# A change to a kernel

A Trainium2 kernel in raw Bass. Each change is traced through the code before it is run; then its result is given, and at the end why.

## The inputs

From the reference program:

~~~python
kernel_name = 'mk_cond_resid_d2_seqx_r2_ee6db1'
~~~

The reference program's inputs, by name, type and shape:

~~~text
x: float32 [32, 128, 512]
cond_64: float32 [32, 64]
fside_16xSxS_0: float32 [16, 128, 128]
mask_BxS_bk0: bool [32, 128]
L0_cond_wt: float32 [8, 512]
L0_cond_wg: float32 [8, 64]
L0_cond_w_gate: float32 [8, 512, 256]
L0_cond_w_up: float32 [8, 512, 256]
L0_cond_w_down: float32 [8, 256, 512]
L0_cond_sw_gate: float32 [512, 512]
L0_cond_sw_up: float32 [512, 512]
L0_cond_sw_down: float32 [512, 512]
L1_cond_g_in: float32 [512]
L1_cond_null_attn_bias: float32 [16]
L1_cond_Wq: float32 [512, 1024]
L1_cond_Wkv: float32 [512, 128]
L1_cond_Wo: float32 [1024, 512]
L1_cond_g_out: float32 [512]
~~~

## The kernel

This version passes the check below. Parts that the changes do not touch are left out, as marked.

~~~python
from contextlib import ExitStack
import concourse.bass as bass
from concourse import mybir
ALU = mybir.AluOpType
ACT = mybir.ActivationFunctionType
AX = mybir.AxisListType
F32 = mybir.dt.float32
F32R = mybir.dt.float32r
BF16 = mybir.dt.bfloat16
I32 = mybir.dt.int32
U8 = mybir.dt.uint8
P = 128
NEG = -1.0e38
# ... lines 14 to 16 left out
def since(eng, sem, count):
    if isinstance(count, int) and count <= 0:
        return
    eng.wait_ge(sem, count)
# ... lines 21 to 28 left out
def split3(pe, out, stat, mov, start, stop):
    (sh, sl), (mh, ml) = stat, mov
    pe.matmul(out, sh, mh, start=start, stop=False)
    pe.matmul(out, sh, ml, start=False, stop=False)
    return pe.matmul(out, sl, mh, start=False, stop=stop)
def moe_attention(nc, x, cond, fside, mask, wt, wg, w_gate, w_up, w_down, sw_gate, sw_up, sw_down,
                  g_in, null_bias, wq, wkv, wo, g_out, out):
    NB, S, H = x.shape
    E, _, M = w_gate.shape
    G = cond.shape[1]
# ... lines 39 to 44 stand in the diff
    MAXT = NT // P
    EARLY = 12
    AHEAD = NB - 2 * EARLY
# ... lines 48 to 53 stand in the diff
    ctx = ExitStack()
    arena = ctx.enter_context(nc.sbuf_tensor("arena", [P, (end - base) // 32 * 32 - 64], U8))
    cursor = {}
    def region(name, at):
        cursor[name] = [at, at]
    def sb(where, name, shape, dt):
        size = {F32: 4, F32R: 4, I32: 4, BF16: 2, U8: 1}[dt]
        for d in shape[1:]:
            size *= d
        t = nc.alloc_sbuf_tensor_at(name, shape, dt, offset=cursor[where][1])
        cursor[where][1] += (size + 31) // 32 * 32
        assert cursor[where][1] <= end, (name, cursor[where][1] - end)
        return t
# ... lines 67 to 71 left out
    region("shared", base + EXPERT_BYTES)
    region("work", base + EXPERT_BYTES + SHARED_BYTES)
    region("route", base + EXPERT_BYTES + SHARED_BYTES + WORK_BYTES)
    region("tiny", base + EXPERT_BYTES + SHARED_BYTES + WORK_BYTES + ROUTE_BYTES)
    region("attn_a", cursor["experts"][0])
# ... lines 77 to 99 stand in the diff
    ones_f = sb("route", "ones_f", [NB, P], F32)
    tok = sb("tiny", "tok", [P, NB], F32)
    rank8 = sb("route", "rank8", [P, E], F32)
    steps128 = sb("route", "steps128", [P, MAXT - 1], F32)
    slots = sb("route", "slots", [P, NSLOT], F32)
    zeros = sb("tiny", "zeros", [P, P], F32)
    wt_row = sb("route", "wt_row", [E, H], F32)
    wg_row = sb("route", "wg_row", [E, G], F32)
    cond_row = sb("route", "cond_row", [NB, G], F32)
    wtT = sb("route", "wtT", [P, KC, E], F32)
    wgT = sb("route", "wgT", [G, E], F32)
    condT = sb("route", "condT", [G, NB], F32)
    glog = sb("route", "glog", [NB, E], F32)
    gdiag = sb("route", "gdiag", [NB, NB, E], F32)
    r = {k: sb("route", "r_" + k, [P, NB, E], F32) for k in ("logit", "oh1", "oh2", "a", "b")}
    picks = sb("route", "picks", [P, NB, E], BF16)
    c = {k: sb("tiny", "c_" + k, [P, NB], F32) for k in ("max1", "max2", "t", "sum", "w1", "w2", "p")}
    small = {k: sb("route", "s_" + k, [P, E], F32) for k in ("n", "tiles", "ends", "base", "z")}
    many = sb("route", "many", [P, E, MAXT - 1], F32)
# ... lines 119 to 127 stand in the diff
    NH = null_bias.shape[0]
    D = G
    QC = NH * D // P
    KW = 2 * D + D + NH
    woh, wol = (sb("attn_a", f"wo_{half}", [P, QC, H], F32R) for half in "hl")
# ... lines 133 to 140 left out
    wq_raw = sb("wq_raw", "wq_raw", [P, 2, NH * D], F32)
    vzh, vzl = (sb("attn_w", f"vz_{half}", [P, 4, 4, D], F32R) for half in "hl")
# ... lines 143 to 147 left out
    kzh, kzl = (sb("attn_b", f"kz_{half}", [P, 2, 2, 2, P], F32R) for half in "hl")
# ... lines 149 to 153 left out
    bias = sb("attn_c", "bias", [P, NH, P], F32)
    null_tmp = sb("prep", "null_tmp", [P, NH * D], F32)
    gout = sb("attn_c", "gout", [P, H], F32)
    wox = sb("attn_c", "wox", [P, H], F32R)
    ident_b = sb("tiny", "ident_b", [P, P], BF16)
    mask_in = sb("prep", "mask_in", [NB, P // 4], I32)
    mneg = sb("tiny", "mneg", [P, P], BF16)
    gin = sb("prep", "gin", [P, KC], F32)
    gin8 = sb("prep", "gin8", [P, KC], F32)
    nkb = sb("prep", "nkb", [P, D], F32)
    nvc = sb("tiny", "nvc", [P, 1], F32)
    nbb = sb("tiny", "nbb", [P, NH], F32)
    SEL = 3 * 32
    region("nvsel", cursor["attn_b"][0] + 16 * 1024)
    nvsel = sb("nvsel", "nvsel", [P, QC * SEL], F32)
    wnull = sb("prep", "wnull", [P, KC, NH], F32)
    wkv_raw = sb("prep", "wkv_raw", [P, KC, 2 * D], F32)
    nln = sb("tiny", "nln", [P, 4, NH], F32)
    a16 = {k: sb("tiny", "a_" + k, [P, NH], F32) for k in ("max", "negm", "shift", "sum", "p0", "tot", "rs")}
    p0pad = sb("attn_w", "p0pad", [P, P], F32)
    p0T = sb("attn_w", "p0T", [P, P], F32R)
    ln = {k: sb("tiny", "ln_" + k, [P, n], F32) for k, n in (("st", 6), ("mv", 2), ("ve", 1), ("rs", 1))}
    fl = {k: sb("tiny", "fl_" + k, [P, n], F32) for k, n in (("st", 6), ("mv", 2), ("ve", 1), ("rs", 1))}
    half_neg = sb("tiny", "half_neg", [P, 1], F32)
    eps = sb("tiny", "eps", [P, 1], F32)
    spare = sb("tiny", "spare", [1, 6], F32)
    cur_y = sb("tiny", "cur_y", [P, 4, 2], I32)
    assert cursor["attn_c"][1] <= cursor["tiny"][0] and cursor["prep"][1] <= prep_end
    x1_dram = nc.dram_tensor("x1_dram", (NT, H), F32, kind="Internal").ap()
    ps = [ctx.enter_context(nc.psum_tensor(f"bank{j}", [P, 512], F32)) for j in range(8)]
    T_, H_, L_, D_ = ps[0], ps[1], ps[2], ps[3]
    GB, UB = ps[4:6], ps[6:8]
    names = {}
    def sem(name):
        names[name] = ctx.enter_context(nc.semaphore(name))
        return names[name]
    consts = sem("consts_written")
    small_in = sem("small_inputs_in")
    raw_in = [sem(f"shared_raw_in{j}") for j in range(3)]
# ... lines 193 to 198 stand in the diff
    raw_ok, lg = sem("early_xT_copied"), sem("early_logits_done")
    route_v, picks_ok, ranks_ok = sem("route_step"), sem("picks_ready"), sem("ranks_done")
# ... lines 201 to 206 left out
    sg, lk, hd = sem("gate_scaled"), sem("leaky_done"), sem("hidden_done")
    ht, hhi, hlo = sem("h_turned"), sem("hT_high"), sem("hT_low")
# ... lines 209 to 220 stand in the diff
    null_s, wn_ok = sem("null_step"), sem("null_weights_ready")
    wk_hi, wk_lo = sem("wk_high"), sem("wk_low")
# ... lines 223 to 237 left out
    def at(i, s, d):
        return i + (s + d) // 4, (s + d) % 4
# ... lines 240 to 242 left out
    ORDER = (("x", "v", "k", "q0", "q1", "p0"), ("x", "v", "q2", "q3", "p0"))
    def event(i, s, what):
# ... lines 245 to 247 left out
        done = [(t, w) for t in range(4) for w in ORDER[t % 2] if 4 * i + t + ahead.get(w, 2) < NB]
        return FIRST + 22 * i + done.index((s, what))
    def bank_of(i, s, what):
        return event(i if isinstance(i, int) else 0, s, what) % 2
# ... lines 252 to 258 stand in the diff
        sp.wait_ge(wk_lo, KC)
        sp.dma_start(gout[:], g_out.rearrange("(a h) -> a h", a=1).to_broadcast([P, H])).then_inc(wo_in, 16)
        def load_mix(i, s):
# ... lines 262 to 266 left out
            sp.dma_start(x1[:, par, :], mix_dram[bass.ts(b, P), :]).then_inc(z_in[par], 16)
        def store_x1(i, s):
# ... lines 269 to 272 left out
            sp.dma_start(x1_dram[bass.ts(b, P), :], x1[:, par, :]).then_inc(x1_out[par], 16)
        def load_resid(i, s):
# ... lines 275 to 277 left out
            sp.dma_start(resid[:, par, :], x1_dram[bass.ts(b, P), :]).then_inc(rb_in[par], 16)
        def store_out(i, s):
# ... lines 280 to 283 left out
            sp.dma_start(out[bass.ds(b, 1)].rearrange("a s h -> (a s) h"), ob[:, par, :]).then_inc(o_out[par], 16)
        load_mix(0, 0)
        load_mix(0, 1)
# ... lines 287 to 292 stand in the diff
        for s in range(2, 4):
            store_x1(0, s)
        def slot(i, s):
            load_mix(*at(i, s, 4))
            load_resid(i, s)
            store_x1(*at(i, s, 4))
            store_out(*at(i, s, -1))
        quads(sp, NB, slot)
        store_out(NB // 4 - 1, 3)
# ... lines 302 to 317 stand in the diff
        pl.wait_ge(edn, NSLOT)
        pl.wait_ge(eyc, NSLOT)
        for j in range(2):
            pl.wait_ge(ys_out[j], 16 * (NSLOT // 2))
        def gather(i, s):
# ... lines 323 to 325 left out
            if isinstance(b, int) and b >= 2 or not isinstance(b, int):
# ... lines 327 to 330 left out
                else:
                    pl.wait_ge(pj, event(*at(i, s, -5), "x") + 1)
# ... lines 333 to 346 left out
        def normal(i, s, hf):
# ... lines 348 to 350 left out
            pl.tensor_tensor(prob[:, hs, :], prob[:, hs, :],
                             a16["rs"][:, hs].unsqueeze(2).to_broadcast([P, NH // 2, P]), ALU.mult).then_inc(norm_ok, 1)
        def finish(i, s):
# ... lines 354 to 357 left out
            pl.tensor_tensor(fl["ve"][:], fl["mv"][:, 1:2], eps[:], ALU.add).then_inc(f_ve, 1)
# ... lines 359 to 361 left out
            pl.tensor_tensor(ob[:, par, :], ob[:, par, :], gout[:], ALU.mult).then_inc(f_g, 1)
            pl.wait_ge(f_g, b + 1)
            pl.wait_ge(rb_in[par], 8 * (b - par) + 16)
# ... lines 365 to 377 stand in the diff
            scale_in(*at(i, s, 4))
            normal(i, s, 1)
            finish(*at(i, s, -1))
        quads(pl, NB, slot)
        finish(NB // 4 - 1, 3)
    def wq_high(act, k):
# ... lines 384 to 386 left out
        act.wait_ge(wq_in[k % 2], 16 * (k // 2 + 1))
        act.activation(wqh[:, k, :], wq_raw[:, k % 2, :], ACT.Copy, scale=gin8[:, k:k + 1]).then_inc(wq_hi, 1)
# ... lines 389 to 391 left out
        act.wait_ge(null_s, 2 * k + 2)
        act.activation(wkh[:, k, 3 * D:KW], wnull[:, k, :], ACT.Copy).then_inc(wk_hi, 1)
# ... lines 394 to 420 left out
    SB = ps[0:4]
    OB = ps[4:6]
# ... lines 423 to 427 left out
    def evacuate(eng, kind):
        mine, done = (pj_hi, pj) if kind == "h" else (pj_lo, pj_hi)
# ... lines 430 to 437 left out
        def v(i, s, m, par):
# ... lines 439 to 441 left out
            if kind == "l":
                ins = eng.scalar_tensor_tensor(nln[:, s, :], src[:, D:D + NH], -1.0, nbb[:], ALU.mult, ALU.subtract)
            ins.then_inc(mine, 1)
        def k(i, s, m, par):
            src, q = bank(m, par), (s // 2) % 2
            for j in range(2):
                rows = slice(j * D, (j + 1) * D)
# ... lines 449 to 451 left out
        def q(i, s, m, par, c):
            src, pr = bank(m, par), (s // 2) % 2
            halves(eng, kind, qTh[:, pr, 2 * c:2 * c + 2, :], qTl[:, pr, 2 * c:2 * c + 2, :],
                   src[:].rearrange("p (c n) -> p c n", c=2)).then_inc(mine, 1)
        def p0(i, s, m, par):
            src, rows = bank(m, par), slice(0, P) if kind == "h" else slice(32, 64)
            halves(eng, kind, p0T[rows, :], p0T[rows, :], src[rows, 0:P]).then_inc(mine, 1)
# ... lines 459 to 465 stand in the diff
            act.wait_ge(shift_ok, 2 * b + hf + 1)
            for h in range(hf * NH // 2, (hf + 1) * NH // 2):
                if h % (NH // 2) == NH // 4:
# ... lines 469 to 473 left out
        def pv(i, s):
# ... lines 475 to 477 left out
            for m in range(2):
# ... lines 479 to 482 left out
                act.activation(oTh[:, cs, :], OB[m][:].rearrange("p (c n) -> p c n", c=QC // 2), ACT.Copy).then_inc(pv_hi, 1)
        def turned(i, s):
            b = 4 * i + s
            for n in range(4):
                act.wait_ge(pt_d, 4 * b + n + 1)
                since(act, pv_d, 2 * b)
                act.activation(pTh[:, 4 * n:4 * n + 4, :], SB[n][:].rearrange("p (h n) -> p h n", h=4), ACT.Copy).then_inc(pt_hi, 1)
        def split_wo(n):
# ... lines 491 to 493 left out
            cs = slice(2 * (n - 3), 2 * (n - 2))
# ... lines 495 to 501 stand in the diff
            exps(i, s, 0)
            projections(i, s, "v", v=v)
            pv(*at(i, s, -1))
# ... lines 505 to 525 left out
    def projections(i, s, which, **make):
        for what in ORDER[s % 2]:
            kind = what[0]
# ... lines 529 to 536 left out
    def attention_vector(dve):
# ... lines 538 to 612 left out
        def out_norm(i, s):
# ... lines 614 to 618 left out
            dve.tensor_scalar(ob[:, par, :], OB[0][:], fl["mv"][:, 0:1], fl["rs"][:, 0:1],
                              ALU.subtract, ALU.mult).then_inc(f_n, 1)
# ... lines 621 to 624 left out
                   SB[n][:].rearrange("p (h n) -> p h n", h=4)).then_inc(pt_lo, 1)
# ... lines 626 to 632 stand in the diff
            if n >= 3:
                dve.wait_ge(wo_hi, n - 2)
                cs = slice(2 * (n - 3), 2 * (n - 2))
# ... lines 636 to 641 stand in the diff
            scores(i, s, 0)
# ... lines 643 to 663 left out
    def attention_tensor(pe):
# ... lines 665 to 667 left out
        def x(i, s, m, par):
# ... lines 669 to 671 left out
            for kk in range(KC):
                mm = pe.transpose(dst[:, kk * P:(kk + 1) * P], y1[:, j, kk * P:(kk + 1) * P], ident[:])
            mm.then_inc(pj, 1)
        def v(i, s, m, par):
# ... lines 676 to 678 left out
            for kk in range(KC):
                mm = split3(pe, dst[:, 0:D + NH], (xnh[:, q_, kk, cols], xnl[:, q_, kk, cols]),
                            (wkh[:, kk, 2 * D:KW], wkl[:, kk, 2 * D:KW]), kk == 0, kk == KC - 1)
            mm.then_inc(pj, 1)
        def columns(dst, w, q_):
            for kk in range(KC):
                mm = split3(pe, dst, (w[0][:, kk, :], w[1][:, kk, :]), (xnh[:, q_, kk, :], xnl[:, q_, kk, :]),
# ... lines 686 to 690 left out
        def q(i, s, m, par, cc):
            dst = bank(m, par)
            for j in range(2):
                cols = slice((2 * cc + j) * P, (2 * cc + j + 1) * P)
                mm = columns(dst[:, j * 2 * P:(j + 1) * 2 * P], (wqh[:, :, cols], wql[:, :, cols]), (s // 2) % 2)
            mm.then_inc(pj, 1)
        def scores(i, s):
# ... lines 698 to 705 left out
            for n in range(4):
# ... lines 707 to 709 left out
                for cc in (2 * n, 2 * n + 1):
                    mm = split3(pe, SB[n][:, (cc % 2) * 2 * P:(cc % 2 + 1) * 2 * P],
# ... lines 712 to 715 left out
        def turn_probs(i, s):
            b = 4 * i + s
            for n in range(4):
                if n % 2 == 0:
                    pe.wait_ge(norm_ok, 2 * b + n // 2 + 1)
                for h in range(4 * n, 4 * n + 4):
                    mm = pe.transpose(SB[n][:, (h % 4) * P:(h % 4 + 1) * P], prob[:, h, :], ident[:])
# ... lines 723 to 727 left out
        def pv(i, s):
# ... lines 729 to 731 left out
            for m in range(2):
# ... lines 733 to 736 left out
                for j in range(2):
                    hs = slice(8 * m + j, 8 * m + 8, 2)
                    mm = split3(pe, OB[m][:], (vzh[:, s, 2 * j:2 * j + 2, :].rearrange("p a d -> p (a d)"),
# ... lines 740 to 742 left out
        def out_projection(i, s):
# ... lines 744 to 753 left out
            pe.matmul(OB[0][:], p0T[:], wox[:], start=False, stop=True).then_inc(wo_d, 1)
        pe.wait_ge(wq_lo, KC)
# ... lines 756 to 760 left out
        for cc in range(QC):
            mm = pe.matmul(SB[0][0:SEL, :], nvsel[:, cc * SEL:(cc + 1) * SEL], wo_raw[:, cc, :],
                           start=(cc == 0), stop=(cc == QC - 1))
        mm.then_inc(nvw_done, 1)
        def slot(i, s):
            scores(i, s)
            projections(i, s, "x", x=x)
            pv(*at(i, s, -1))
            projections(i, s, "vkq", v=v, k=k, q=q)
            out_projection(*at(i, s, -1))
            turn_probs(i, s)
# ... lines 772 to 777 stand in the diff
        with eng.Fori(1, EARLY // 4) as i:
# ... lines 779 to 790 left out
    def _(pl):
        pl.memset(ident[:], 0.0).then_inc(consts, 1)
        pl.memset(below[:], 1.0).then_inc(consts, 1)
# ... lines 794 to 799 stand in the diff
        pl.affine_select(out=below[:], in_=below[:], compare_op=ALU.is_gt, fill=0.0, base=0,
                         pattern=[[1, P]], channel_multiplier=-1).then_inc(consts, 1)
        exact = dict(allow_small_or_imprecise_dtypes=True)
        pl.iota(tok[:], pattern=[[P, NB]], base=0, channel_multiplier=1, **exact).then_inc(consts, 1)
        pl.iota(rank8[:], pattern=[[-1, E]], base=E, channel_multiplier=0, **exact).then_inc(consts, 1)
        pl.iota(steps128[:], pattern=[[P, MAXT - 1]], base=P, channel_multiplier=0, **exact).then_inc(consts, 1)
        pl.iota(slots[:], pattern=[[1, NSLOT]], base=0, channel_multiplier=0, **exact).then_inc(consts, 1)
# ... lines 807 to 820 left out
        def gather(i, s):
# ... lines 822 to 832 left out
            pl.indirect_dma_start(xb[:, s, :], None, x_flat,
                                  bass.IndirectOffsetOnAxis(ap=cur_idx[:, s, :], axis=0)).then_inc(gath[s], 16)
# ... lines 835 to 837 left out
    def _(sp):
# ... lines 839 to 841 left out
        def load_late(m):
            since(sp, et, m - 1)
            sp.dma_start(xe[:, m % 2, :], x[EARLY + m]).then_inc(xe_in[m % 2], 16)
# ... lines 845 to 848 left out
        for m in range(2, AHEAD + 2):
# ... lines 850 to 855 stand in the diff
            sp.dma_start(mix_dram[bass.ts(t, P), :], mixb[:, s % 2, :]).then_inc(mix_out[s % 2], 16)
            if not (isinstance(i, int) and i == NB // 4 - 1):
                sp.dma_start(xb[:, s, :], x[bass.ds(t + 4, 1)].rearrange("a s h -> (a s) h")).then_inc(x_in[s], 16)
        for t in range(EARLY):
# ... lines 860 to 868 stand in the diff
                for q in range(4):
                    sp.wait_ge(scat[q], 2 * 16 * NB // 4)
# ... lines 871 to 877 stand in the diff
                sp.dma_start(nvc[j * D:(j + 1) * D, :], cond[1:2, :].rearrange("a d -> d a")).then_inc(a_small, 16)
        sp.dma_start(nkb[:], cond[0:1, :].to_broadcast([P, D])).then_inc(a_small, 16)
        sp.dma_start(nbb[:], null_bias.rearrange("(a h) -> a h", a=1).to_broadcast([P, NH])).then_inc(a_small, 16)
        sp.dma_start(mask_in[:], mask).then_inc(a_small, 16)
# ... lines 882 to 903 stand in the diff
        attention_sync(sp)
    @block.scalar
    def _(act):
        for j, w in enumerate((sw_gate, sw_up, sw_down)):
            act.dma_start(raw[j][:], w.rearrange("(k p) n -> p k n", p=P)).then_inc(raw_in[j], 16)
        def late_copy(m, bank, buf, read):
            act.wait_ge(et, m + 1)
            since(act, elg, read)
            act.activation(xT0[:, buf], bank[:].rearrange("p (k n) -> p k n", k=KC), ACT.Copy).then_inc(ec, 1)
        for m in range(AHEAD):
            late_copy(m, (T_, D_)[m % 2], m % 2, m - 1)
            if m % 2 and m // 2 < 3:
                act.wait_ge(raw_in[m // 2], 16)
                act.activation(sh_w[m // 2][0][:], raw[m // 2][:], ACT.Copy).then_inc(sh_hi, 1)
        def xhigh(n, par):
            since(act, xt, n + 1)
            since(act, ud, n - 1)
            act.activation(xTh[:, par], T_[:].rearrange("p (k n) -> p k n", k=KC), ACT.Copy).then_inc(xhi, 1)
        def raw_copy(n):
# ... lines 923 to 928 stand in the diff
            if early:
# ... lines 930 to 935 stand in the diff
            if early:
                late_copy(AHEAD + n, T_, 1, AHEAD + n)
# ... lines 938 to 943 stand in the diff
            since(act, ht, n + 1)
            since(act, dd, n)
# ... lines 946 to 956 stand in the diff
                act.activation(c["t"][:], c["p"][:], ACT.Exp).then_inc(exp_ok, 1)
# ... lines 958 to 962 left out
        hhigh(NB - 1)
# ... lines 964 to 970 stand in the diff
                excopy(n + 1, 1 - par)
# ... lines 972 to 978 stand in the diff
            since(act, edn, n + 1)
            if isinstance(n, int) and n < 2:
                act.wait_ge(mix_out[par], 16 * (NB // 2))
            else:
                act.wait_ge(ys_out[par], 8 * (n - par))
            act.activation(yb[:, par, :], UB[par][:], ACT.Copy).then_inc(eyc, 1)
        excopy(0, 0)
        for s in range(4):
            step2(0, s)
        for k in range(KC):
# ... lines 989 to 998 stand in the diff
        dve.wait_ge(prep_t, 1)
# ... lines 1000 to 1002 left out
        count = [0]
        def link(ins):
            ins.then_inc(route_v, 1)
            count[0] += 1
            dve.wait_ge(route_v, count[0])
# ... lines 1008 to 1012 left out
        dve.wait_ge(consts, N_CONST)
# ... lines 1014 to 1045 left out
        def hlow(n):
# ... lines 1047 to 1049 left out
            dve.tensor_tensor(hTl[:], H_[:].rearrange("p (k n) -> p k n", k=KC), hTh[:].bitcast(F32),
                              ALU.subtract).then_inc(hlo, 1)
        def leaky(n, par):
            since(dve, sg, n + 1)
            dve.tensor_tensor(act_h[:, par, :], act_h[:, par, :], GB[par][:], ALU.max).then_inc(lk, 1)
        def hidden(n, par):
            since(dve, ud, n + 1)
            since(dve, lk, n + 1)
            dve.tensor_tensor(act_h[:, par, :], act_h[:, par, :], UB[par][:], ALU.mult).then_inc(hd, 1)
        def mix(n, par, slot):
            if isinstance(n, int) and n < 0:
                return
            since(dve, dd, n + 1)
# ... lines 1063 to 1076 stand in the diff
            link(dve.reciprocal(c["sum"][:], c["sum"][:]))
            link(dve.tensor_tensor(c["w2"][:], c["t"][:], c["sum"][:], ALU.mult))
            link(dve.scalar_tensor_tensor(c["p"][:], c["sum"][:], TINY, c["w2"][:], ALU.add, ALU.add))
            link(dve.reciprocal(c["p"][:], c["p"][:]))
# ... lines 1081 to 1095 left out
            link(dve.tensor_tensor_scan(small["ends"][:], small["tiles"][:], small["z"][:], 0.0, ALU.add, ALU.add))
            link(dve.tensor_tensor(small["base"][:], small["ends"][:], small["tiles"][:], ALU.subtract))
            link(dve.tensor_scalar(small["base"][:], small["base"][:], float(P), None, ALU.mult))
        def slots_of_tokens():
            link(dve.tensor_tensor(tb, tb, ta, ALU.subtract))
            link(dve.tensor_tensor(ta, tb, over_t(small["base"][:]), ALU.add))
            link(dve.tensor_tensor(tb, ta, L_[:, 0:NB * E].rearrange("p (t e) -> p t e", e=E), ALU.add))
            for k, oh in enumerate((oh1, oh2)):
# ... lines 1104 to 1108 left out
                else:
                    link(step)
# ... lines 1111 to 1118 stand in the diff
            if t == EARLY:
                first_pick()
            if t == EARLY + 1:
# ... lines 1122 to 1127 left out
            if t == NB - 2:
                dve.wait_ge(ids_T, 1)
                dve.tensor_copy(idx[:], L_[:, 0:NSLOT]).then_inc(idx_ok, 1)
        shared_steps(dve, step1, after1)
# ... lines 1132 to 1150 stand in the diff
            with dve.Fori(1 + 4 * k, 5 + 4 * k) as i:
                for s in range(4):
                    step2(i, s)
# ... lines 1154 to 1160 stand in the diff
        pe.wait_ge(consts, N_CONST)
        pe.wait_ge(small_in, 16 * N_SMALL)
# ... lines 1163 to 1167 left out
        def late_turn(m, par, bank):
            pe.wait_ge(xe_in[par], 8 * (m - par) + 16)
            for k in range(KC):
                mm = pe.transpose(bank[:, k * P:(k + 1) * P], xe[:, par, k * P:(k + 1) * P], ident[:])
            mm.then_inc(et, 1)
        def logits(t, buf, done):
            o = L_[:, bass.ds(t * E, E)]
            for k in range(KC):
                mm = pe.matmul(o, xT0[:, buf, k, :], wtT[:, k, :], start=(k == 0), stop=(k == KC - 1))
            mm.then_inc(done, 1)
# ... lines 1178 to 1191 left out
        def turn(i, s, early):
# ... lines 1193 to 1200 left out
            for k in range(KC):
                mm = pe.transpose(T_[:, k * P:(k + 1) * P], xb[:, s, k * P:(k + 1) * P], ident[:])
            mm.then_inc(xt, 1)
        def turn_h(n, par):
# ... lines 1205 to 1208 left out
            for k in range(KC):
                mm = pe.transpose(H_[:, k * P:(k + 1) * P], act_h[:, par, k * P:(k + 1) * P], ident[:])
            mm.then_inc(ht, 1)
        def project(bank, par, w):
            for k in range(KC):
                mm = split3(pe, bank[:], (xTh[:, par, k], xTl[:, par, k]), (w[0][:, k], w[1][:, k]),
                            k == 0, k == KC - 1)
            return mm
        def down(n):
# ... lines 1218 to 1221 left out
            for k in range(KC):
                mm = split3(pe, D_[:], (hTh[:, k], hTl[:, k]), (sh_w[2][0][:, k], sh_w[2][1][:, k]),
# ... lines 1224 to 1246 left out
        def after1(t):
# ... lines 1248 to 1252 left out
            if t == NB - 2:
                pe.wait_ge(ids_row_in, 16)
                pe.transpose(L_[:, 0:NSLOT], id_row[:], ident[0:NSLOT, 0:NSLOT]).then_inc(ids_T, 1)
# ... lines 1256 to 1258 left out
        def eturn(i, s):
# ... lines 1260 to 1262 left out
            for k in range(KC):
                mm = pe.transpose(T_[:, k * P:(k + 1) * P], xb[:, s, k * P:(k + 1) * P], ident[:])
            mm.then_inc(ext, 1)
        def eturn_h(n, par):
            if isinstance(n, int) and n < 0:
                return
            since(pe, ehd, n + 1)
            since(pe, ehc, n)
# ... lines 1271 to 1305 stand in the diff
        turn_h(NB - 1, (NB - 1) % 2)
        down(NB - 1)
# ... lines 1308 to 1318 left out
def kernel(x, cond_64, fside_16xSxS_0, mask_BxS_bk0, L0_cond_wt, L0_cond_wg, L0_cond_w_gate, L0_cond_w_up,
# ... lines 1320 to 1331 left out
    ins = [nc.dram_tensor(f"in_{name}_dram", a.shape, mybir.dt.from_np(a.dtype), kind="ExternalInput").ap()
# ... lines 1333 to 1338 left out
~~~

## The check

Each version is built for the chip and then run in the instruction-level simulator with its race detector on. The run must end, and the outputs must be finite and agree with the reference within bounds. A version can fail by a data race, a semaphore race, a deadlock, NaN or inf, wrong values, a read of memory that it has not written, or a refusal by the build. The simulator fills memory that was never written with NaN and refuses most reads of bytes that still belong to an earlier tile.

## Change 1, to the kernel above

~~~diff
--- before.py
+++ after.py
@@ -39,6 +39,8 @@
     SM = sw_gate.shape[1]
     KC = H // P
     MC = M // P
+    ROW = 2 * M
+    assert H == ROW
     NT = NB * S
     NSLOT = 2 * NT // P + E
     NSLOT = (NSLOT + 3) // 4 * 4
@@ -48,6 +50,8 @@
     x_flat = x.rearrange("b s h -> (b s) h")
     mix_dram = nc.dram_tensor("mix_dram", (NT, H), F32, kind="Internal").ap()
     ids_dram = nc.dram_tensor("ids_dram", (NSLOT * P, 1), F32, kind="Internal").ap()
+    PAIRS = E * (KC + MC) // 2
+    lo_dram = nc.dram_tensor("lo_dram", (PAIRS, P, 2 * ROW), F32, kind="Internal").ap()
     ys_dram = nc.dram_tensor("ys_dram", (NSLOT * P, H), F32, kind="Internal").ap()
     base = (nc.sbuf_base + 31) // 32 * 32
     end = nc.sbuf_usable_end
@@ -77,23 +81,28 @@
     region("attn_w", cursor["shared"][0])
     region("attn_b", cursor["work"][0])
     region("attn_c", cursor["route"][0])
-    wgu = sb("experts", "wgu", [P, E, KC, 2 * M], F32)
-    wdn = sb("experts", "wdn", [P, E, MC, H], F32)
+    ex_w = sb("experts", "ex_w", [P, E, KC + MC, ROW], F32R)
     raw = [sb("stage", f"raw{j}", [P, KC, SM], F32) for j in range(3)]
     sh_w = [[sb("shared", f"sw{j}{half}", [P, KC, SM], F32R) for half in "hl"] for j in range(3)]
     xb = sb("work", "xb", [P, 4, H], F32)
-    xT0 = sb("work", "xT0", [P, 2, KC, P], F32)
-    region("prep", cursor["work"][1])
     xTh = sb("work", "xTh", [P, 2, KC, P], F32R)
     xTl = sb("work", "xTl", [P, 2, KC, P], F32R)
+    region("prep", cursor["work"][1])
     act_h = sb("work", "act_h", [P, 2, SM], F32)
     hTh = sb("work", "hTh", [P, KC, P], F32R)
     hTl = sb("work", "hTl", [P, KC, P], F32R)
     prep_end = cursor["work"][1]
     mixb = sb("work", "mixb", [P, 2, H], F32)
     eact = sb("work", "eact", [P, 2, M], F32)
-    ehT = sb("work", "ehT", [P, 2, MC, P], F32)
+    ehTh = sb("work", "ehTh", [P, MC, P], F32R)
+    ehTl = sb("work", "ehTl", [P, MC, P], F32R)
+    region("ex_lo", cursor["work"][1])
+    ex_lo = sb("ex_lo", "ex_lo", [P, 2, KC + MC, ROW], F32R)
+    xT0 = sb("work", "xT0", [P, 2, KC, P], F32)
     xe = sb("work", "xe", [P, 2, H], F32)
+    region("split", cursor["route"][0])
+    ex_high = sb("split", "ex_high", [P, 2 * ROW], F32R)
+    ex_low = sb("split", "ex_low", [P, 2, 2 * ROW], F32R)
     ident = sb("tiny", "ident", [P, P], F32)
     below = sb("route", "below", [P, P], BF16)
     ones_b = sb("route", "ones_b", [P, P], BF16)
@@ -119,9 +128,13 @@
     per_slot = sb("route", "per_slot", [P, NSLOT, E - 1], F32)
     pos = sb("tiny", "pos", [P, NB, 2], I32)
     e_of_slot = sb("tiny", "e_of_slot", [P, 4 + NSLOT], I32)
+    low_of_slot = sb("tiny", "low_of_slot", [P, 4 + NSLOT], I32)
+    tile_ends = sb("tiny", "tile_ends", [P, E], I32)
+    signs = sb("tiny", "signs", [P, E - 1], F32)
     cur_pos = sb("tiny", "cur_pos", [P, 4, 2], I32)
     cur_tok = sb("tiny", "cur_tok", [P, 4, 1], F32)
-    id_row = sb("tiny", "id_row", [NSLOT, P], F32)
+    region("id_row", cursor["ex_lo"][1])
+    id_row = sb("id_row", "id_row", [NSLOT, P], F32)
     idx = sb("tiny", "idx", [P, NSLOT], I32)
     cur_idx = sb("tiny", "cur_idx", [P, 4, 1], I32)
     yb = mixb
@@ -193,6 +206,9 @@
     sh_hi, sh_lo = sem("shared_high_split"), sem("shared_low_split")
     prep_t, prep_c = sem("router_weights_turned"), sem("router_weights_copied")
     experts_in = sem("expert_weights_in")
+    wh, wl, wc = sem("expert_high_made"), sem("expert_low_made"), sem("expert_high_buffer_free")
+    low_out = [sem(f"expert_low_stored{s}") for s in range(2)]
+    low_in = sem("expert_low_in")
     x_in = [sem(f"x_tile_in{s}") for s in range(4)]
     xe_in = [sem(f"late_tile_in{s}") for s in range(2)]
     et, ec, elg = sem("late_turned"), sem("late_copied"), sem("late_logits_done")
@@ -209,12 +225,13 @@
     mixed = sem("mix_ready")
     mix_out = [sem(f"mix_stored{s}") for s in range(2)]
     gath = [sem(f"gathered{s}") for s in range(4)]
-    ext, exc = sem("e_x_turned"), sem("e_xT_copied")
+    ext, exh, exc = sem("e_x_turned"), sem("e_xT_high"), sem("e_xT_low")
     egu, esg, elk, ehd = sem("e_gate_up_done"), sem("e_gate_scaled"), sem("e_leaky_done"), sem("e_hidden_done")
-    eht, ehc, edn, eyc = sem("e_h_turned"), sem("e_hT_copied"), sem("e_down_done"), sem("e_y_copied")
+    eht, ehh, ehc, edn, eyc = sem("e_h_turned"), sem("e_hT_high"), sem("e_hT_low"), sem("e_down_done"), sem("e_y_copied")
     ys_out = [sem(f"ys_stored{s}") for s in range(2)]
-    N_FILLS, N_CONST = 5, 11
+    N_FILLS, N_CONST = 7, 13
     N_SMALL = 3
+    bias_ok = sem("bias_masked")
     a_small, bias_in, wq_in, wo_in = sem("attn_small_in"), sem("bias_in"), [sem("wq_in0"), sem("wq_in1")], sem("wo_in")
     a_const, g8_ok = sem("attn_consts"), sem("gain_scaled")
     wq_hi, wq_lo = sem("wq_high"), sem("wq_low")
@@ -252,7 +269,7 @@
     def wait_apart(eng, sem, count, word):
         eng.wait_ge(sem, count)
         eng.memset(spare[:, word:word + 1], 0.0)
-    N_ASMALL = 7
+    N_ASMALL, N_ACONST = 7, 9
     def attention_sync(sp):
         sp.wait_ge(edn, NSLOT)
         sp.wait_ge(null_s, 2 * KC)
@@ -287,6 +304,7 @@
         for j in range(2):
             sp.wait_ge(y_in[j], 32)
         sp.dma_start(wo_raw[:], wo.rearrange("(c p) n -> p c n", p=P)).then_inc(wo_in, 16)
+        sp.dma_start(bias[:], fside.rearrange("h i j -> i h j")).then_inc(bias_in, 16)
         for s in range(2):
             store_x1(0, s)
             load_mix(0, s + 2)
@@ -302,16 +320,13 @@
         for j in range(2):
             sp.wait_ge(o_out[j], 16 * (NB // 2))
     def attention_gpsimd(pl):
-        pl.wait_ge(bias_in, 16)
-        pl.affine_select(out=bias[:], in_=bias[:], compare_op=ALU.is_ge, fill=NEG, base=0,
-                         pattern=[[0, NH], [-1, P]], channel_multiplier=1).then_inc(a_const, 1)
         pl.memset(half_neg[:], -0.5).then_inc(a_const, 1)
         pl.memset(eps[:], EPS).then_inc(a_const, 1)
         pl.tensor_copy(ident_b[:], ident[:]).then_inc(a_const, 1)
         pl.wait_ge(wq_lo, KC)
         pl.wait_ge(wk_lo, KC)
         pl.wait_ge(null_s, 2 * KC)
-        for z in (vzh, vzl, wox, p0pad):
+        for z in (vzh, vzl, p0pad):
             pl.memset(z[:].bitcast(F32), 0.0).then_inc(a_const, 1)
         pl.tensor_copy(cur_y[:], pos[:, 0:4, :])
         pl.drain()
@@ -365,13 +380,16 @@
             pl.tensor_tensor(ob[:, par, :], ob[:, par, :], resid[:, par, :], ALU.add).then_inc(f_o, 1)
         for s in range(2):
             gather(0, s)
-        for z in (kzh, kzl):
+        for z in (kzh, kzl, wox):
             pl.memset(z[:].bitcast(F32), 0.0).then_inc(a_const, 1)
-        pl.wait_ge(a_const, 10)
+        pl.wait_ge(a_const, N_ACONST)
         for s in range(4):
             scale_in(0, s)
             if s < 2:
                 gather(0, s + 2)
+        pl.wait_ge(bias_in, 16)
+        pl.affine_select(out=bias[:], in_=bias[:], compare_op=ALU.is_ge, fill=NEG, base=0,
+                         pattern=[[0, NH], [-1, P]], channel_multiplier=1).then_inc(bias_ok, 1)
         def slot(i, s):
             gather(*at(i, s, 4))
             normal(i, s, 0)
@@ -459,7 +477,7 @@
         return x, v, k, q, p0
     def attention_scalar(act):
         act.wait_ge(edn, NSLOT)
-        act.wait_ge(a_const, 10)
+        act.wait_ge(a_const, N_ACONST)
         x, v, k, q, p0 = evacuate(act, "h")
         def exps(i, s, hf, halfway=lambda: None):
             b = 4 * i + s
@@ -495,7 +513,7 @@
             act.activation(woh[:, cs, :], wo_raw[:, cs, :], ACT.Copy).then_inc(wo_hi, 1)
         first(x, v, k, q, split_wo)
         act.wait_ge(nvw_done, 1)
-        act.wait_ge(a_const, 10)
+        act.wait_ge(a_const, N_ACONST)
         act.activation(wox[0:SEL, :], SB[0][0:SEL, :], ACT.Copy).then_inc(wox_hi, 1)
         def slot(i, s):
             projections(i, s, "x", x=x)
@@ -626,7 +644,7 @@
         for s in range(2):
             norm_in(0, s)
             norm_apply(0, s)
-        dve.wait_ge(a_const, 10)
+        dve.wait_ge(a_const, N_ACONST)
         def between(n):
             if n < 4:
                 (norm_apply if n % 2 else norm_in)(0, 2 + n // 2)
@@ -636,6 +654,7 @@
                 dve.tensor_tensor(wol[:, cs, :], wo_raw[:, cs, :], woh[:, cs, :].bitcast(F32),
                                   ALU.subtract).then_inc(wo_lo, 1)
         first(x, v, k, q, between)
+        dve.wait_ge(bias_ok, 1)
         dve.wait_ge(wox_hi, 1)
         dve.tensor_tensor(wox[64:SEL, :], SB[0][64:SEL, :], wox[64:SEL, :].bitcast(F32), ALU.subtract).then_inc(wox_lo, 1)
         def slot(i, s):
@@ -772,6 +791,10 @@
         quads(pe, NB, slot)
         pv(NB // 4 - 1, 3)
         out_projection(NB // 4 - 1, 3)
+    assert PAIRS == 2 * (NB - 4 - EARLY - 4)
+    ex_rows = ex_w[:].rearrange("p e (a b) n -> p (e a) (b n)", b=2)
+    def pair(i, s, u):
+        return 8 * (i - (EARLY // 4 + 1)) + 2 * s + u
     def shared_steps(eng, step, after=lambda t: None):
         for s in range(4):
             step(0, s, True)
@@ -794,6 +817,8 @@
         pl.memset(ones_b[:], 1.0).then_inc(consts, 1)
         pl.memset(ones_f[:], 1.0).then_inc(consts, 1)
         pl.memset(zeros[:], 0.0).then_inc(consts, 1)
+        pl.memset(signs[:, 0:E - 1:2], 1.0).then_inc(consts, 1)
+        pl.memset(signs[:, 1:E - 1:2], -1.0).then_inc(consts, 1)
         pl.wait_ge(consts, N_FILLS)
         pl.affine_select(out=ident[:], in_=ident[:], compare_op=ALU.not_equal, fill=1.0, base=0,
                          pattern=[[-1, P]], channel_multiplier=1).then_inc(consts, 1)
@@ -850,6 +875,10 @@
             load_late(m)
         sp.wait_ge(consts, N_CONST)
         sp.dma_start(ids_dram.rearrange("(a b) o -> a (b o)", b=P), zeros[0:NSLOT, :]).then_inc(ids_zero, 16)
+        def load_low(e):
+            n = PAIRS // E
+            sp.dma_start(ex_lo[:, e % 2].bitcast(F32).rearrange("p (a b) n -> p a (b n)", b=2),
+                         lo_dram[n * e:n * (e + 1)].rearrange("a p n -> p a n")).then_inc(low_in, 16)
         def store_mix(i, s):
             t = 4 * i + s
             sp.wait_ge(mixed, t + 1)
@@ -860,9 +889,19 @@
             store_mix(t // 4, t % 4)
             if AHEAD + 2 + t < NB - EARLY:
                 load_late(AHEAD + 2 + t)
-        with sp.Fori(EARLY // 4, NB // 4 - 1) as i:
+        for s in range(3):
+            store_mix(EARLY // 4, s)
+        with sp.Fori(EARLY // 4 + 1, NB // 4 - 1) as i:
             for s in range(4):
-                store_mix(i, s)
+                for u in range(2):
+                    q = pair(i, s, u)
+                    sp.wait_ge(wl, q + 1)
+                    sp.dma_start(lo_dram[bass.ds(q, 1)].rearrange("a p n -> (a p) n"), ex_low[:, u, :].bitcast(F32)).then_inc(low_out[u], 16)
+                store_mix(*at(i, s, -1))
+        store_mix(NB // 4 - 2, 3)
+        for u in range(2):
+            sp.wait_ge(low_out[u], 16 * PAIRS // 2)
+        load_low(0)
         for s in range(4):
             store_mix(NB // 4 - 1, s)
             if s == 0:
@@ -871,7 +910,6 @@
                 sp.dma_start(id_row[:], ids_dram.rearrange("(a b) o -> a (b o)", b=P)).then_inc(ids_row_in, 16)
         sp.wait_ge(idx_ok, 1)
         sp.wait_ge(dd, NB)
-        sp.dma_start(bias[:], fside.rearrange("h i j -> i h j")).then_inc(bias_in, 16)
         with nc.allow_non_contiguous_dma(reason="columns of a few hundred elements"):
             sp.dma_start(gin[:], g_in.rearrange("(k p) -> p k", p=P)).then_inc(a_small, 16)
             for j in range(2):
@@ -882,22 +920,14 @@
         sp.dma_start(wkv_raw[:], wkv.rearrange("(k p) n -> p k n", p=P)).then_inc(a_small, 16)
         for k in range(2):
             sp.dma_start(wq_raw[:, k, :], wq[k * P:(k + 1) * P, :]).then_inc(wq_in[k], 16)
-        def store_y(i, s):
-            n = 4 * i + s
-            sp.wait_ge(eyc, n + 1)
-            sp.dma_start(ys_dram[bass.ts(n, P), :], yb[:, s % 2, :]).then_inc(ys_out[s % 2], 16)
-        for s in range(4):
-            store_y(0, s)
-        for k in range(KC):
-            with sp.Fori(1 + 4 * k, 5 + 4 * k) as i:
-                for s in range(4):
-                    store_y(i, s)
-            if k < 2:
-                sp.wait_ge(wq_hi, k + 1)
-                sp.wait_ge(null_s, 2 * (k + 1))
-                sp.dma_start(wq_raw[:, k, :], wq[(k + 2) * P:(k + 3) * P, :]).then_inc(wq_in[k], 16)
-        for s in range(4):
-            store_y(NSLOT // 4 - 1, s)
+        for e in range(1, E):
+            sp.wait_ge(low_in, 16 * e)
+            if e >= 2:
+                done = sp.value_load(tile_ends[0:1, e - 2:e - 1], min_val=1, max_val=NSLOT)
+                sp.wait_ge(edn, done)
+            else:
+                sp.wait_ge(wc, PAIRS + 1)
+            load_low(e)
         for s in range(2):
             sp.wait_ge(mix_out[s], 16 * (NB // 2))
             sp.wait_ge(ys_out[s], 16 * (NSLOT // 2))
@@ -923,6 +953,13 @@
             since(act, xt, n + 1)
             since(act, lg, n)
             act.activation(xT0[:, 0], T_[:].rearrange("p (k n) -> p k n", k=KC), ACT.Copy).then_inc(raw_ok, 1)
+        def split_high(i, s, u):
+            if isinstance(i, int):
+                return
+            q = pair(i, s, u)
+            act.wait_ge(wc, q + 1)
+            act.activation(ex_high[:], ex_rows[:, bass.ds(q, 1), :].bitcast(F32).rearrange("p a n -> p (a n)"),
+                           ACT.Copy).then_inc(wh, 1)
         def step1(i, s, early):
             n, par = 4 * i + s, s % 2
             last = isinstance(i, int) and n == NB - 1
@@ -930,6 +967,8 @@
                 raw_copy(n + 1)
             if not last:
                 xhigh(n + 1, 1 - par)
+            if not early:
+                split_high(i, s, 0)
             since(act, gd, n + 1)
             since(act, ht, n - 1)
             act.activation(act_h[:, par, :], GB[par][:], ACT.Copy, scale=LEAK).then_inc(sg, 1)
@@ -938,6 +977,8 @@
                 if isinstance(i, int):
                     load_expert(n)
             hhigh(n - 1)
+            if not early:
+                split_high(i, s, 1)
         def hhigh(n):
             if isinstance(n, int) and n < 0:
                 return
@@ -946,11 +987,15 @@
             act.activation(hTh[:], H_[:].rearrange("p (k n) -> p k n", k=KC), ACT.Copy).then_inc(hhi, 1)
         def load_expert(e):
             for j, w in enumerate((w_gate, w_up)):
-                act.dma_start(wgu[:, e, :, j * M:(j + 1) * M], w[e].rearrange("(k p) m -> p k m", p=P)).then_inc(experts_in, 16)
-            act.dma_start(wdn[:, e], w_down[e].rearrange("(k p) n -> p k n", p=P)).then_inc(experts_in, 16)
+                act.dma_start(ex_w[:, e, 0:KC, j * M:(j + 1) * M].bitcast(F32),
+                              w[e].rearrange("(k p) m -> p k m", p=P)).then_inc(experts_in, 16)
+            act.dma_start(ex_w[:, e, KC:, :].bitcast(F32), w_down[e].rearrange("(k p) n -> p k n", p=P)).then_inc(experts_in, 16)
         def after1(t):
-            if t < EARLY + 4:
-                load_expert(4 + t - EARLY)
+            if t < EARLY + 2:
+                load_expert(4 + 2 * (t - EARLY))
+                load_expert(5 + 2 * (t - EARLY))
+            if t == EARLY + 3:
+                act.wait_ge(experts_in, 16 * 3 * E)
             if t == EARLY + 2:
                 act.wait_ge(soft_ok, 1)
                 act.activation(r["a"][:], r["b"][:], ACT.Exp).then_inc(exp_ok, 1)
@@ -964,7 +1009,7 @@
         def excopy(n, par):
             since(act, ext, n + 1)
             since(act, egu, n - 1)
-            act.activation(xT0[:, par], T_[:].rearrange("p (k n) -> p k n", k=KC), ACT.Copy).then_inc(exc, 1)
+            act.activation(xTh[:, par], T_[:].rearrange("p (k n) -> p k n", k=KC), ACT.Copy).then_inc(exh, 1)
         def step2(i, s):
             n, par = 4 * i + s, s % 2
             if not (isinstance(i, int) and n == NSLOT - 1):
@@ -972,7 +1017,20 @@
             since(act, egu, n + 1)
             since(act, eht, n - 1)
             act.activation(eact[:, par, :], GB[par][:, 0:M], ACT.Copy, scale=LEAK).then_inc(esg, 1)
+            ehhigh(n - 1)
             ycopy(n - 1, 1 - par)
+            store_y(n - 2, par)
+        def ehhigh(n):
+            if isinstance(n, int) and n < 0:
+                return
+            since(act, eht, n + 1)
+            since(act, edn, n)
+            act.activation(ehTh[:], H_[:, 0:M].rearrange("p (k n) -> p k n", k=MC), ACT.Copy).then_inc(ehh, 1)
+        def store_y(n, par):
+            if isinstance(n, int) and n < 0:
+                return
+            since(act, eyc, n + 1)
+            act.dma_start(ys_dram[bass.ts(n, P), :], yb[:, par, :]).then_inc(ys_out[par], 16)
         def ycopy(n, par):
             if isinstance(n, int) and n < 0:
                 return
@@ -989,10 +1047,16 @@
             with act.Fori(1 + 4 * k, 5 + 4 * k) as i:
                 for s in range(4):
                     step2(i, s)
+            if k == 1 or k == 2:
+                act.wait_ge(wq_lo, k)
+                act.dma_start(wq_raw[:, k - 1, :], wq[(k + 1) * P:(k + 2) * P, :]).then_inc(wq_in[k - 1], 16)
             wq_high(act, k)
         for s in range(4):
             step2(NSLOT // 4 - 1, s)
+        ehhigh(NSLOT - 1)
         ycopy(NSLOT - 1, (NSLOT - 1) % 2)
+        store_y(NSLOT - 2, NSLOT % 2)
+        store_y(NSLOT - 1, (NSLOT - 1) % 2)
         attention_scalar(act)
     @block.vector
     def _(dve):
@@ -1063,14 +1127,33 @@
             if not (isinstance(n, int) and n < 2):
                 dve.wait_ge(mix_out[par], 8 * (n - par))
             dve.tensor_tensor(mixb[:, par, :], xb[:, slot, :], D_[:], ALU.add).then_inc(mixed, 1)
+        def split_low(i, s, u):
+            if isinstance(i, int):
+                return
+            q = pair(i, s, u)
+            rows = ex_rows[:, bass.ds(q, 1), :].rearrange("p a n -> p (a n)")
+            dve.wait_ge(wh, q + 1)
+            dve.tensor_tensor(ex_low[:, u, :], rows.bitcast(F32), ex_high[:].bitcast(F32), ALU.subtract).then_inc(wl, 1)
+            dve.wait_ge(wl, q + 1)
+            dve.tensor_scalar(rows, ex_high[:].bitcast(F32), 1.0, None, ALU.mult).then_inc(wc, 1)
+        def low_stored(i, s, u):
+            if not isinstance(i, int):
+                dve.wait_ge(low_out[u], 8 * (pair(i, s, u) - u) + 16)
         def step1(i, s, early):
             n, par = 4 * i + s, s % 2
             if not (isinstance(i, int) and n == NB - 1):
                 xlow(n + 1, 1 - par)
+            if not early:
+                split_low(i, s, 0)
             leaky(n, par)
             hlow(n - 1)
             hidden(n, par)
+            if not early:
+                low_stored(i, s, 0)
+                split_low(i, s, 1)
             mix(n - 1, 1 - par, (s + 3) % 4)
+            if not early:
+                low_stored(i, s, 1)
         def weights_of_tokens():
             dve.wait_ge(exp_ok, 2)
             link(dve.tensor_reduce(c["sum"][:], ta, AX.X, ALU.add))
@@ -1111,8 +1194,12 @@
             link(dve.tensor_tensor(per_slot[:], slots[:].unsqueeze(2).to_broadcast([P, NSLOT, E - 1]),
                                    small["ends"][:, 0:E - 1].unsqueeze(1).to_broadcast([P, NSLOT, E - 1]), ALU.is_ge))
             link(dve.tensor_reduce(many_flat, per_slot[:], AX.X, ALU.add))
-            dve.tensor_copy(e_of_slot[:, 4:], many_flat).then_inc(route_v, 1)
-            count[0] += 1
+            link(dve.tensor_copy(e_of_slot[:, 4:], many_flat))
+            link(dve.tensor_tensor(per_slot[:], per_slot[:], signs[:].unsqueeze(1).to_broadcast([P, NSLOT, E - 1]), ALU.mult))
+            link(dve.tensor_reduce(many_flat, per_slot[:], AX.X, ALU.add))
+            link(dve.tensor_copy(low_of_slot[:, 4:], many_flat))
+            link(dve.tensor_copy(tile_ends[:], small["ends"][:]))
+            dve.memset(spare[:, 5:6], 0.0).then_inc(wc, 1)
         many_flat = many[:].rearrange("p a b -> p (a b)")[:, 0:NSLOT]
         xlow(0, 0)
         def after1(t):
@@ -1132,19 +1219,27 @@
         hlow(NB - 1)
         mix(NB - 1, (NB - 1) % 2, 3)
         names["route_total"] = count[0]
-        def ehcopy(n, par):
+        def exlow(n, par):
+            since(dve, exh, n + 1)
+            since(dve, egu, n - 1)
+            dve.tensor_tensor(xTl[:, par], T_[:].rearrange("p (k n) -> p k n", k=KC), xTh[:, par].bitcast(F32),
+                              ALU.subtract).then_inc(exc, 1)
+        def ehlow(n):
             if isinstance(n, int) and n < 0:
                 return
-            since(dve, eht, n + 1)
-            since(dve, edn, n - 1)
-            dve.tensor_copy(ehT[:, par], H_[:, 0:M].rearrange("p (k n) -> p k n", k=MC)).then_inc(ehc, 1)
+            since(dve, ehh, n + 1)
+            dve.tensor_tensor(ehTl[:], H_[:, 0:M].rearrange("p (k n) -> p k n", k=MC), ehTh[:].bitcast(F32),
+                              ALU.subtract).then_inc(ehc, 1)
         def step2(i, s):
             n, par = 4 * i + s, s % 2
-            ehcopy(n - 1, 1 - par)
+            if not (isinstance(i, int) and n == NSLOT - 1):
+                exlow(n + 1, 1 - par)
+            ehlow(n - 1)
             since(dve, esg, n + 1)
             dve.tensor_tensor(eact[:, par, :], eact[:, par, :], GB[par][:, 0:M], ALU.max).then_inc(elk, 1)
             since(dve, elk, n + 1)
             dve.tensor_tensor(eact[:, par, :], eact[:, par, :], GB[par][:, M:2 * M], ALU.mult).then_inc(ehd, 1)
+        exlow(0, 0)
         for s in range(4):
             step2(0, s)
         for k in range(KC):
@@ -1154,7 +1249,7 @@
             wq_low(dve, k)
         for s in range(4):
             step2(NSLOT // 4 - 1, s)
-        ehcopy(NSLOT - 1, (NSLOT - 1) % 2)
+        ehlow(NSLOT - 1)
         attention_vector(dve)
     @block.tensor
     def _(pe):
@@ -1271,35 +1366,38 @@
             for k in range(MC):
                 mm = pe.transpose(H_[:, k * P:(k + 1) * P], eact[:, par, k * P:(k + 1) * P], ident[:])
             mm.then_inc(eht, 1)
-        def edown(n, par, e):
+        def halves_of(tile, row):
+            return (ex_w[:, bass.ds(tile[0], 1), row, :].rearrange("p a n -> p (a n)"),
+                    ex_lo[:, bass.ds(tile[1], 1), row, :].rearrange("p a n -> p (a n)"))
+        def edown(n, par, tile):
             if isinstance(n, int) and n < 0:
                 return
             since(pe, ehc, n + 1)
             since(pe, eyc, n - 1)
             for k in range(MC):
-                mm = pe.matmul(UB[par][:], ehT[:, par, k], wdn[:, bass.ds(e, 1), k, :].rearrange("p a n -> p (a n)"),
-                               start=(k == 0), stop=(k == MC - 1))
+                mm = split3(pe, UB[par][:], (ehTh[:, k], ehTl[:, k]), halves_of(tile, KC + k), k == 0, k == MC - 1)
             mm.then_inc(edn, 1)
         def expert(n):
-            return pe.value_load(e_of_slot[0:1, bass.ds(4 + n, 1)], min_val=0, max_val=E - 1)
-        def step2(i, s, e_prev):
+            return (pe.value_load(e_of_slot[0:1, bass.ds(4 + n, 1)], min_val=0, max_val=E - 1),
+                    pe.value_load(low_of_slot[0:1, bass.ds(4 + n, 1)], min_val=0, max_val=1))
+        def step2(i, s, before):
             n, par = 4 * i + s, s % 2
             if not (isinstance(i, int) and n == NSLOT - 1):
                 eturn(i + (s == 3), (s + 1) % 4)
-            e = expert(n)
+            tile = expert(n)
             if s == 0 and not (isinstance(i, int) and i == 0):
-                e_prev = expert(n - 1)
+                before = expert(n - 1)
             since(pe, exc, n + 1)
             since(pe, ehd, n - 1)
+            pe.wait_ge(low_in, 16 * (tile[0] + 1))
             for k in range(KC):
                 if k == KC // 2:
                     eturn_h(n - 1, 1 - par)
-                mm = pe.matmul(GB[par][:], xT0[:, par, k], wgu[:, bass.ds(e, 1), k, :].rearrange("p a n -> p (a n)"),
-                               start=(k == 0), stop=(k == KC - 1))
+                mm = split3(pe, GB[par][:], (xTh[:, par, k], xTl[:, par, k]), halves_of(tile, k), k == 0, k == KC - 1)
             mm.then_inc(egu, 1)
-            edown(n - 1, 1 - par, e_prev)
-            return e
-        pe.wait_ge(experts_in, 16 * 3 * E)
+            edown(n - 1, 1 - par, before)
+            return tile
+        pe.wait_ge(wc, PAIRS + 1)
         pe.wait_ge(route_v, names["route_total"])
         pe.wait_ge(xlo, NB)
         eturn(0, 0)
~~~

### Trace

1. Hunks, in order.
 - Shapes: ROW, PAIRS, `lo_dram`; `wgu`/`wdn` become `ex_w` (F32R).
 - Memory: `xT0` and `prep` move; `ehTh/ehTl`, `ex_lo`, `ex_high`, `ex_low` are new; `id_row` leaves tiny; `low_of_slot`, `tile_ends`, `signs` are added.
 - Semaphores: wh, wl, wc, low_out, low_in, exh, ehh, bias_ok; constants 7/13/9.
 - Attention: the bias load, its mask and the `wox` memset move later.
 - SP: low-half stores in the shared loop, `load_low`, no y stores. ACT: `split_high`, expert loads, `ehhigh`, `store_y`, second wq loads. DVE: `split_low`, `low_stored`, signed slot sums, `exlow`, `ehlow`. PE: `split3` expert matmuls and a wait on low_in.

2. Sizes. `xTh` fills a 512-column bank, so H = 512, KC = 4, ROW = 512, M = 256, MC = 2. `range(KC)` loops of four trips each between slots 0 and NSLOT//4-1 give NSLOT = 72, so with 2·NB + E = 72 and `PAIRS == 2*(NB-20)`, PAIRS = 3E, the solution is NB = 32, E = 8, PAIRS = 24. `ex_w` has 8·6·512 words, equal to the old 8·4·512 + 8·2·512.

3. Constants. Fills: ident, below, ones_b, ones_f, zeros, two signs = 7. Two affine_selects and four iotas make 13. a_const: half_neg, eps, ident_b, vzh, vzl, p0pad, kzh, kzl, wox = 9. All agree.

4. Pair handshake, first trip i=4, s=0: q=0. ACT `act.wait_ge(wc, q + 1)` needs 1, supplied by the `spare` memset at the end of `slots_of_tokens`, after every route link. DVE waits wh 1, writes ex_low, wl 1, waits it, rewrites the rows, wc 2. For q=1 ACT needs wc 2. Middle, i=5, s=2: q=12 needs wc 13, reached after pair 11. Last, i=6, s=3: q=23, wc ends at 25, which PE awaits as `PAIRS + 1`. Static i=3 and i=7 return at once on all engines.

5. Does SP's new order stall DVE? SP at step n takes wl for two pairs, then `store_mix(*at(i, s, -1))`, needing mixed = n. DVE at step n: split u0, leaky, hlow, hidden, `low_stored` u0, split u1, mix(n-1), `low_stored` u1. The mix wait at n-1 needs the store of n-3, which SP issued two steps earlier. Low_out[0] at q=2 is 8·2+16 = 32, two stores. For q=23, 8·22+16 = 192 = 16·24/2. Tiles 12, 13, 14 go before the loop, 15 on its first trip, 27 after it. No cycle.

6. Are the overlays free? `ex_high` and `ex_low` lie on route, 12 KiB. ACT writes after wc ≥ 1, behind the routing chain; DVE writes follow ACT. The listed route tensors already total about 14 KiB. `ex_lo` starts where `xT0` and `xe` now stand; `xe` is last read by the late turns and `xT0` by the late logits, which precede routing, hence precede the low stores SP awaits. Region constants are left out, so where `ex_lo` ends relative to route and tiny is not printed.

7. Could `load_low(0)` overwrite `ex_high` before the last row rewrite reads it? SP waits on low_out (after wl, not wc). But before that, `store_mix(NB // 4 - 2, 3)` waits mixed ≥ 28, incremented by mix(27), in DVE's step 28, well behind the rewrite. The Trainium skill's PSUM page calls the VectorE queue strict FIFO and says engine-attached updates fire at completion. `load_low(1)` waits wc 25 explicitly. Ordered even if the regions meet.

8. Low buffer indexing. ex_rows index q = 3e + a; `load_low(e)` reads rows 3e..3e+2 into 6 rows of 512. Signs +1, -1, ... over ends ≤ slot sum to e mod 2, matching `ex_lo[:, e % 2]`. Each load waits low_in 16·e first, so one is in flight at a time; PE needs 16·(e+1).

9. Reuse and deadlock. `load_low(e)` waits edn ≥ tile_ends[e-2], all tiles of the buffer's former owner finished. At the first tile n of expert e, PE waits on low_in before `edown(n - 1)`, so edn = n-1 only. The load needs ends[e-2] ≤ ends[e-1] - 1: expert e-1 must own at least one tile. With 8192 picks over eight experts that is expected; an expert without a tile would hang. `min_val=1` likewise needs a tile of expert 0.

10. Second-phase splits. ACT at n: excopy(n+1), esg, ehhigh(n-1), ycopy(n-1), store_y(n-2). DVE: exlow(n+1), ehlow(n-1), elk, ehd. PE: eturn(n+1), half GB, eturn_h(n-1), rest, edown(n-1). ehh n needs eht n, produced mid-step without ehc n; edown needs ehc n afterwards. First trip skips negatives; n=71 is finished by `ehhigh(NSLOT - 1)` and `ehlow(NSLOT - 1)`. `ehhigh` waits edn ≥ n before overwriting `ehTh`, and that edown followed ehc, so DVE's read is closed too. T_ is released by exc, now after both readers; H_ by ehc, the same way.

11. Y stores. ycopy(n-1) needs stores to n-3, issued the step before; 8·(n-par) counts them. The tail issues 70 and 71 with parities 0 and 1. All 36 per parity reach the later waits.

12. wq reload. At k=1 ACT waits wq_lo 1 and loads rows 2P..3P into half 0; k=2 likewise for half 1. The null step also reads `wq_raw`, and SP's old null_s wait is gone. The ACT lines waiting `null_s, 2 * k + 2` appear to sit in the body of `wq_high`, run for k-1 earlier; lines 389 to 391 are left out.

13. Prep now starts 16 KiB into work and spans act_h, hTh, hTl: 8 KiB. Printed items: 4096+128+32+32+256+256+2048 = 6848 bytes, inside the assert. `nvsel` at 16 KiB now covers `null_tmp`; its writer is left out, though gpsimd waits `null_s, 2 * KC` early.

14. Bias. Its DMA follows `sp.wait_ge(edn, NSLOT)`, after the last `ex_lo` read; mask follows bias_in, and DVE waits bias_ok before slots. `wox` is zeroed after edn as well, and ACT waits nine before writing it.

15. Operands. PE writes PSUM, moving width is 512, F32R halves come through rounding copies or DMA of rounded words. Value loads on PE double; register room is not shown, and the Trainium skill does not say.

16. Weighing: no fault closes as certain. The riskiest access is the `load_low` overwrite, closed by `sp.wait_ge(edn, done)` and low_in. Residual doubts are unseen region sizes, registers and an expert without a tile. The forecast is a pass.

Verdict before the run: it passes the check (chance of passing: 73 in 100).

### Result

The version passed the check.

## Why change 1 passed

A near version failed with a data race:

~~~text
RaceCondition: Single-core race (core 0)
WRITE(ex_w_49) without proper synchronization with prior op READ(ex_w_49) which is DVE instruction #147, but this WRITE is only synchronized with DVE instructions through #145.
Prior Instruction I-3516 : DVE TensorTensor out=[dt.float32r@ex_low_73_set:[[2048, 128], [1, 1024]]] in=[dt.float32@ex_w_49_set:R[DVE_tmp_3521][[24576, 128], [1, 1024]], dt.float32@ex_high_72_set:[[1024, 128], [1, 1024]]] op=AluOpType.subtract  update:S[expert_low_made]++1
[cut]
~~~

From that version to this one:

~~~diff
--- before.py
+++ after.py
@@ -890,5 +890,5 @@
             if AHEAD + 2 + t < NB - EARLY:
                 load_late(AHEAD + 2 + t)
-        for s in range(4):
+        for s in range(3):
             store_mix(EARLY // 4, s)
         with sp.Fori(EARLY // 4 + 1, NB // 4 - 1) as i:
@@ -898,5 +898,6 @@
                     sp.wait_ge(wl, q + 1)
                     sp.dma_start(lo_dram[bass.ds(q, 1)].rearrange("a p n -> (a p) n"), ex_low[:, u, :].bitcast(F32)).then_inc(low_out[u], 16)
-                store_mix(i, s)
+                store_mix(*at(i, s, -1))
+        store_mix(NB // 4 - 2, 3)
         for u in range(2):
             sp.wait_ge(low_out[u], 16 * PAIRS // 2)
@@ -1134,5 +1135,6 @@
             dve.wait_ge(wh, q + 1)
             dve.tensor_tensor(ex_low[:, u, :], rows.bitcast(F32), ex_high[:].bitcast(F32), ALU.subtract).then_inc(wl, 1)
-            dve.tensor_copy(rows, ex_high[:]).then_inc(wc, 1)
+            dve.wait_ge(wl, q + 1)
+            dve.tensor_scalar(rows, ex_high[:].bitcast(F32), 1.0, None, ALU.mult).then_inc(wc, 1)
         def low_stored(i, s, u):
             if not isinstance(i, int):
~~~

The place that could most easily have broken is the in-place split of `ex_rows`. DVE reads `rows` to form `ex_low`, then writes `ex_high` back over the same 1024 words. The line that keeps them apart is `dve.wait_ge(wl, q + 1)`, because wl is incremented by the subtract itself.

The near version had no such wait. Its write followed directly on the same queue, and the message fits that: a WRITE of `ex_w` against a prior READ, the TensorTensor subtract that updates `expert_low_made`, with that WRITE synchronized with DVE instructions only "through #145" while the read is #147. The writing instruction is cut from the message, but the row rewrite is the only printed write of `ex_w` that comes after that read. The rule comes from the message: the checker does not accept queue order on DVE for a write after a read. Waits between instructions of one engine are often required.

The other differing lines bear on other things. The write became a `tensor_scalar` by 1.0 on an F32 view; no run shows that this part was needed. `store_mix(*at(i, s, -1))`, `range(3)` and the store of tile 27 after the loop shift SP's mix stores by one tile. DVE issues mix(n-1) in step n only after `low_stored(i, s, 0)`, which needs that step's u=0 store. With `range(4)` and `store_mix(i, s)`, SP waits for mix(n-1) before it issues that store, so by the code the two would wait on each other, already at tile 15. The message reports only the race and does not touch this.

On a chip. No chip run of this version is shown, and a pass in the simulator leaves that open.

The trace in hindsight. The forecast was right, but the deciding protection was only recited: step 4 says "wl 1, waits it, rewrites the rows" and never asks what that wait orders. Step 16 names the `load_low` overwrite as riskiest; the near run points at the row rewrite instead.

Step 7 orders the last rewrite before `load_low(0)` through mixed, the increment of a later DVE instruction. The message is about a write with no wait on the subtract's increment, so it does not count against that step. Step 5's "No cycle" holds because of the shifted mix stores.

Steps 6, 12, 13 and 15 rest in part on left-out lines. The pass settles, for the simulator's run, the register room, region sizes and the wq reload; the hang that step 9 describes for an expert without a tile did not occur.

To carry over. When a change rewrites a buffer in place on VectorE right after reading it, look for a wait on the reader's own semaphore between the two; queue order is not enough for the race detector.
